# A change to a kernel

A Trainium2 kernel in raw Bass. Each change is traced through the code before it is run; then its result is given, and at the end why.

## The inputs

From the reference program:

~~~python
kernel_name = 'mk_gnn_resnorm_d2_gnn_r8_bf14f5'
~~~

The reference program's inputs, by name, type and shape:

~~~text
x: float32 [1250, 512]
src: int32 [21250]
dst: int32 [21250]
edge_attr_4: float32 [21250, 4]
L0_gnn_Ws_self: float32 [3, 512, 512]
L0_gnn_Ws_neigh: float32 [3, 512, 512]
L0_gnn_bs: float32 [3, 512]
L1_gnn_mesh_nfeat: float32 [40962, 512]
L1_gnn_emb_W0: float32 [4, 512]
L1_gnn_emb_b0: float32 [512]
L1_gnn_emb_W1: float32 [512, 512]
L1_gnn_emb_b1: float32 [512]
L1_gnn_emb_g: float32 [512]
L1_gnn_emb_b: float32 [512]
L1_gnn_edge_W0: float32 [1536, 512]
L1_gnn_edge_b0: float32 [512]
L1_gnn_edge_W1: float32 [512, 512]
L1_gnn_edge_b1: float32 [512]
L1_gnn_edge_g: float32 [512]
L1_gnn_edge_beta: float32 [512]
L1_gnn_node_W0: float32 [1024, 512]
L1_gnn_node_b0: float32 [512]
L1_gnn_node_W1: float32 [512, 512]
L1_gnn_node_b1: float32 [512]
L1_gnn_node_g: float32 [512]
L1_gnn_node_beta: float32 [512]
~~~

## The kernel

This version passes the check below. Parts that the changes do not touch are left out, as marked.

~~~python
from collections import namedtuple
from contextlib import ExitStack
import concourse.bass as bass
from concourse import mybir
F32 = mybir.dt.float32
F32R = mybir.dt.float32r
BF16 = mybir.dt.bfloat16
I32 = mybir.dt.int32
I16 = mybir.dt.int16
ALU = mybir.AluOpType
ACT = mybir.ActivationFunctionType
AX = mybir.AxisListType
ds = bass.ds
P = 128
N = 1250
E = 21250
D = 512
A4 = 4
KC = D // P
NB = 10
NPB = N // NB
EP, EC = 125, E // 125
TILES = (E + NB * P) // P
REC = 8
F_DST, F_SRC, F_DSTG, F_ATTR = 0, 1, 2, 3
STK = 32
EPS = 1e-5
SCAT = 17
COLS1 = 8 * SCAT
EVENTS = 2 * NB
RECIP_BITS = 20
RECIP = (1 << RECIP_BITS) // NPB + 1
# ... lines 33 to 39 stand in the diff
def product(pe, out, lhs, rhs, chunks):
    for i, k in enumerate(chunks):
        pe.matmul(out, lhs[0](k), rhs[0](k), start=(i == 0), stop=False, skip_group_check=True)
        pe.matmul(out, lhs[0](k), rhs[1](k), start=False, stop=False, skip_group_check=True)
        last = pe.matmul(out, lhs[1](k), rhs[0](k), start=False, stop=(i == len(chunks) - 1),
                         skip_group_check=True)
    return last
class Chain:
    def __init__(self, engine, sem):
        self.engine, self.sem, self.n = engine, sem, 0
    def after(self, ins):
        self.n += 1
        ins.then_inc(self.sem, 1)
        self.engine.wait_ge(self.sem, self.n)
def rows(vector):
    return vector.rearrange("(a n) -> a n", a=1)
def columns(vector):
    return vector.rearrange("(k p) -> p k", p=P)
def chunked(matrix):
    return matrix.rearrange("(k p) n -> p k n", p=P)
class Region:
    def __init__(self, nc, at, end):
        self.nc, self.at, self.end = nc, at, end
    def __call__(self, name, shape, dt=F32):
# ... lines 64 to 68 left out
        assert self.at <= self.end, (name, self.at, self.end)
        return tensor
SORT_AT, TEMP_AT, FOLD_AT, SBUF_END = 87296, 112128, 132864, 229344
SUMS_AT, LATE_AT, AGG_AT, U_AT, SPARE_AT = 24768, 90624, 104192, 179968, 220928
W_AT, OUT_AT = 70912, 91520
def layer0_tensors(nc):
    late = Region(nc, FOLD_AT, SBUF_END)
    k = {f"w_hi{i}": late(f"b_w_hi{i}", [P, KC, D], F32R) for i in range(2)}
    k.update({f"w_lo{i}": late(f"b_w_lo{i}", [P, KC, D], F32R) for i in range(2)})
    k["bias0"] = late("b_bias0", [P, D])
    for i in range(2):
        k[f"hc{i}"] = late(f"b_hc{i}", [NPB, D])
        k[f"ht_hi{i}"] = late(f"b_ht_hi{i}", [P, KC, P], F32R)
        k[f"ht_lo{i}"] = late(f"b_ht_lo{i}", [P, KC, P], F32R)
    k["u_hi"], k["u_lo"] = late("b_u_hi", [NPB, NB, D], F32R), late("b_u_lo", [NPB, NB, D], F32R)
    k["part2"] = Region(nc, SPARE_AT, SBUF_END)("a_part2", [P, TILES, REC])
# ... lines 85 to 88 left out
    for name in ("degree_at", "degree_runs"):
        k[name] = places[NB]("ab_" + name, [P, EVENTS])
    return k
def phase_a(nc, ctx, t, scratch, keep):
    sort, temp, hot, fold = (Region(nc, at, end) for at, end in (
        (SORT_AT, TEMP_AT), (TEMP_AT, FOLD_AT), (TEMP_AT, FOLD_AT), (FOLD_AT, SBUF_END)))
    def named(region):
        return lambda name, shape, dt=F32: region("a_" + name, shape, dt)
    sb, tmp, fd = named(sort), named(temp), named(fold)
    def sem(name):
        semaphores.append(nc.alloc_semaphore("a_" + name))
        return semaphores[-1]
    semaphores = []
    bank = [ctx.enter_context(nc.psum_tensor(f"a_bank{i}", [P, 512], F32)) for i in range(8)]
    src_i, dst_i = tmp("src_i", [EP, EC], I32), tmp("dst_i", [EP, EC], I32)
    attr_in = tmp("attr_in", [EP, EC * A4])
    where = tmp("where", [EP, EC])
    scaled, bucket = (tmp(n, [EP, EC], I32) for n in ("scaled", "bucket"))
    zero = tmp("zero", [EP, EC])
    mask, scan = tmp("mask", [EP, NB, EC]), tmp("scan", [EP, NB, EC])
    hot_src = [hot(f"a_hot_src{i}", [P, NB * P], BF16) for i in range(GROUP)]
    hot_dst = [hot(f"a_hot_dst{i}", [P, P], BF16) for i in range(GROUP)]
# ... lines 111 to 117 stand in the diff
    full_i, event_end = sb("full_i", [P, NB], I32), sb("event_end", [P, EVENTS], I32)
    event_at, jump = sb("event_at", [P, EVENTS]), sb("jump", [P, EVENTS])
    part_no = sb("part_no", [P, 2])
    slot_i, slot_lo, slot_hi = (sb(n, [EP, EC], I32) for n in ("slot_i", "slot_lo", "slot_hi"))
    row_i = sb("row_i", [EP, EC], I32)
    record = sb("record", [EP, EC, REC])
    tiles_f, ends, starts = (sb(n, [P, NB]) for n in ("tiles_f", "ends", "starts"))
    counts_i = sb("counts_i", [P, NB], I32)
    tile_no, tile_bucket = sb("tile_no", [P, TILES + 1]), sb("tile_bucket", [P, TILES + 1])
    tile_step, tile_flag = sb("tile_step", [P, TILES]), sb("tile_flag", [P, TILES])
    before, ones = sb("before", [P, P]), sb("ones", [P, P])
    pads = sb("pads", [P, TILES * REC])
    stage_row = [sb(f"stage_row{i}", [EP, SCAT], I32) for i in range(2)]
    stage_rec = [sb(f"stage_rec{i}", [EP, SCAT, REC]) for i in range(2)]
    vecs = [sb(f"vecs_{i}", [P, 3, KC]) for i in range(2)]
    cols = [sb(f"cols_{i}", [P, 4, KC]) for i in range(2)]
    shift_sum = sb("shift_sum", [P, KC])
    mean = sb("mean", [P, 2, KC])
# ... lines 136 to 153 left out
        sem(n) for n in ("dst_in", "src_in", "attrs_in", "weights_in", "vecs_in"))
    attr_ok = sem("attr_ok")
    pool_const, dve_const = sem("pool_const"), sem("dve_const")
    pads_out, pads2_out, dve_chain = sem("pads_out"), sem("pads2_out"), sem("dve_chain")
    totals_ok, totals_mm, rows_ok, tables_ok = (sem(n) for n in ("totals_ok", "totals_mm", "rows_ok", "tables_ok"))
    staged, tick = sem("staged"), sem("tick")
    scattered = [sem(f"scattered{i}") for i in range(2)]
    scattered2 = [sem(f"scattered2_{i}") for i in range(2)]
    part2_in, recs_ok = sem("part2_in"), sem("recs_ok")
    columns_turned, columns_ok, fields_mm = sem("columns_turned"), sem("columns_ok"), sem("fields_mm")
    recs_in, next_in = sem("recs_in"), sem("next_in")
    centred, turned, turned_out, gains_ok, bias_mm, cols_ok = (
        sem(n) for n in ("centred", "turned", "turned_out", "gains_ok", "bias_mm", "cols_ok"))
    job_mm, job_copied, job_out_ok, square_mm = (sem(n) for n in ("job_mm", "job_copied", "job_out_ok", "square_mm"))
    row_out_ok = sem("row_out_ok")
    job_out = [sem(f"job_out{i}") for i in range(2)]
    mesh_in = [sem(f"mesh_in{i}") for i in range(2)]
    mesh_stored = [sem(f"mesh_stored{i}") for i in range(2)]
    mesh_turned, mesh_t_ok, mesh_mm, mesh_ok = (sem(n) for n in ("mesh_turned", "mesh_t_ok", "mesh_mm", "mesh_ok"))
# ... lines 173 to 192 stand in the diff
               ("edge_shift", cols[0][:, 2], w0a), ("node_r1", cols[0][:, 1], wnb),
               ("node_r2", cols[1][:, 1], wnb), ("node_count", shift_sum, wnb)]
    NJ = len(matrices) * KC
    ctx.callback(nc.all_engine_barrier)
    ctx.callback(lambda: nc.clear_and_free_semaphores(semaphores))
    block = ctx.enter_context(nc.Block())
    @block.sync
    def _(sp):
        sp.dma_start(dst_i[:], t["dst"].rearrange("(p j) -> p j", p=EP)).then_inc(dst_in, 16)
        sp.dma_start(src_i[:], t["src"].rearrange("(p j) -> p j", p=EP)).then_inc(src_in, 16)
        sp.dma_start(attr_in[:], t["edge_attr_4"].rearrange("(p j) a -> p (j a)", p=EP)).then_inc(attrs_in, 16)
        sp.wait_ge(dve_const, 3)
        sp.dma_start(scratch["records"].rearrange("(p t) f -> p (t f)", p=P), pads[:]).then_inc(pads_out, 16)
        sp.dma_start(w1[0][:], chunked(t["L1_gnn_emb_W1"])).then_inc(weights_in, 16)
        sp.dma_start(w1[1][:], chunked(t["L1_gnn_edge_W1"])).then_inc(weights_in, 16)
        sp.dma_start(w0a[:], chunked(t["L1_gnn_edge_W0"][0:D, :])).then_inc(weights_in, 16)
        sp.dma_start(w0b[:], chunked(t["L1_gnn_edge_W0"][D:2 * D, :])).then_inc(weights_in, 16)
        sp.dma_start(wnb[:], chunked(t["L1_gnn_node_W0"][D:2 * D, :])).then_inc(weights_in, 16)
# ... lines 211 to 221 left out
        sp.dma_start(scratch["records2"].rearrange("(p t) f -> p t f", p=P), k["part2"][:]).then_inc(pads2_out, 16)
        for j in range(NJ):
            name, i = matrices[j // KC][0], j % KC
            sp.wait_ge(job_out_ok, j + 1)
            sp.dma_start(scratch[name][i * P:(i + 1) * P, :], jobs_out[j % 2][:]).then_inc(job_out[j % 2], 16)
        for r in range(len(vectors)):
            sp.wait_ge(row_out_ok, r + 1)
            sp.dma_start(rows(scratch[vectors[r][0]]), rows_out[r % 2][:]).then_inc(job_out[r % 2], 16)
        with sp.Fori(0, NB // 2 - 1) as i:
            for u in range(2):
                sp.wait_ge(mesh_turned, 2 * i + u + 1)
                move_rows(sp, mesh[u][:], node_rows(t["L1_gnn_mesh_nfeat"], 2 * i + 2 + u), mesh_in[u])
            for u in range(2):
                sp.wait_ge(mesh_ok, 2 * i + u + 1)
                move_rows(sp, node_rows(scratch["mesh_table"], 2 * i + u), mesh_out[u][:], mesh_stored[u])
        for u in range(2):
            n = NB - 2 + u
            sp.wait_ge(mesh_ok, n + 1)
            move_rows(sp, node_rows(scratch["mesh_table"], n), mesh_out[u][:], mesh_stored[u])
        sp.dma_start(bias0[:], rows(t["L0_gnn_bs"][0]).broadcast_to([P, D])).then_inc(bias_in, 16)
        sp.wait_ge(w_lo_ok, 2)
        sp.dma_start(w[0][:], chunked(t["L0_gnn_Ws_self"][1])).then_inc(w_next, 16)
        sp.dma_start(w[1][:], chunked(t["L0_gnn_Ws_neigh"][1])).then_inc(w_next, 16)
# ... lines 245 to 262 stand in the diff
        pool.iota(src_grid[:], [[NPB, NB], [1, P]], base=0, channel_multiplier=0).then_inc(pool_const, 1)
        pool.iota(tile_no[:], [[1, TILES + 1]], base=0, channel_multiplier=0,
                  allow_small_or_imprecise_dtypes=True).then_inc(pool_const, 1)
        pool.iota(part_no[:], [[P, 2]], base=0, channel_multiplier=1,
                  allow_small_or_imprecise_dtypes=True).then_inc(pool_const, 1)
        pool.iota(k["grid"][:], [[1, P]], base=0, channel_multiplier=0,
                  allow_small_or_imprecise_dtypes=True).then_inc(pool_const, 1)
        pool.wait_ge(dve_const, 2)
        pool.affine_select(out=k["ident"][:], in_=k["ident"][:], compare_op=ALU.not_equal, fill=1.0, base=0,
                           pattern=[[-1, P]], channel_multiplier=1).then_inc(pool_const, 1)
        pool.affine_select(out=before[:], in_=before[:], compare_op=ALU.is_gt, fill=0.0, base=0,
                           pattern=[[1, P]], channel_multiplier=-1).then_inc(pool_const, 1)
        def stage(u, j, fixed, table, landed):
            at = slice((2 * j + u) * SCAT, (2 * j + u + 1) * SCAT) if fixed else ds((2 * j + u) * SCAT, SCAT)
            if not isinstance(j, int) or j:
                pool.wait_ge(scattered[u], j * (16 * SCAT))
                pool.sem_inc(tick, 1)
            pool.tensor_copy(stage_row[u][:], row_i[:, at]).then_inc(staged, 1)
            pool.tensor_copy(stage_rec[u][:], record[:, at, :]).then_inc(staged, 1)
            pool.wait_ge(staged, (2 * j + u + 1) * 2)
            if not fixed:
                pool.sem_inc(tick, 1)
            for c in range(SCAT):
                pool.indirect_dma_start(table, bass.IndirectOffsetOnAxis(ap=stage_row[u][:, c:c + 1], axis=0),
                                        stage_rec[u][:, c, :], None).then_inc(landed[u], 16)
        pool.memset(k["part2"][:], 0.0).then_inc(pool_const, 1)
        pool.wait_ge(attrs_in, 16)
        pool.tensor_copy(record[:, :, F_ATTR:F_ATTR + A4], attr_in[:].rearrange("p (j a) -> p j a", a=A4)).then_inc(attr_ok, 1)
        pool.wait_ge(attr_ok, 1)
        pool.wait_ge(pads_out, 16)
        pool.wait_ge(rows_ok, 1)
        for u in range(2):
            stage(u, 0, True, scratch["records"], scattered)
        pool.wait_ge(rows_ok, 2)
        with pool.Fori(1, COLS1 // (2 * SCAT)) as j:
            for u in range(2):
                stage(u, j, False, scratch["records"], scattered)
        pool.wait_ge(rows_ok, 3)
        pool.wait_ge(pads2_out, 16)
        for u in range(2):
            stage(u, COLS1 // (2 * SCAT), True, scratch["records2"], scattered2)
# ... lines 304 to 309 stand in the diff
        dve.memset(k["ident"][:], 0.0).then_inc(dve_const, 1)
        dve.memset(before[:], 1.0).then_inc(dve_const, 1)
        chain.after(dve.memset(pads[:], 0.0))
        dve.memset(pads[:].rearrange("p (t f) -> p t f", f=REC)[:, :, F_DST:F_DST + 1], -1.0).then_inc(dve_const, 1)
        dve.memset(ones[:], 1.0).then_inc(dve_const, 1)
        dve.memset(ones16[:], 1.0).then_inc(dve_const, 1)
        dve.memset(zeros16[:], 0.0).then_inc(dve_const, 1)
        dve.memset(zero[:], 0.0)
        dve.memset(record[:, :, F_ATTR + A4:], 0.0)
        dve.memset(k["half"][:], -0.5)
        dve.memset(k["zeros"][:], 0.0)
        dve.wait_ge(dst_in, 16)
        chain.after(dve.tensor_scalar(scaled[:], dst_i[:], float(RECIP), None, ALU.mult))
        chain.after(dve.tensor_scalar(bucket[:], scaled[:], RECIP_BITS, None, ALU.logical_shift_right))
        for c in range(NB):
            last = dve.tensor_scalar(mask[:, c, :], bucket[:], float(c), None, ALU.is_equal)
        chain.after(last)
        for c in range(NB):
# ... lines 328 to 330 left out
        dve.tensor_scalar(totals[:, 0:NB], scan[:, :, COLS1 - 1], 1.0, None, ALU.add)
        dve.tensor_scalar(totals[:, NB:], scan[:, :, EC - 1], 1.0, None, ALU.add).then_inc(totals_ok, 1)
# ... lines 333 to 335 left out
        chain.after(dve.scalar_tensor_tensor(out=record[:, :, F_DST], in0=bucket[:], scalar=-float(NPB), in1=dst_i[:],
                                             op0=ALU.mult, op1=ALU.add))
        dve.tensor_scalar(record[:, COLS1:, F_DST], record[:, COLS1:, F_DST], 1.0, None, ALU.add)
# ... lines 339 to 342 left out
        chain.after(dve.tensor_tensor_scan(out=ends[:], data0=tiles_f[:], data1=k["zeros"][:, 0:NB],
                                           initial=0.0, op0=ALU.add, op1=ALU.add))
        chain.after(dve.tensor_tensor(starts[:], ends[:], tiles_f[:], ALU.subtract))
        chain.after(dve.scalar_tensor_tensor(out=offset[:], in0=starts[0:EP, :], scalar=float(P), in1=bank[0][0:EP, 0:NB],
                                             op0=ALU.mult, op1=ALU.add))
        def rows_of(part, offset):
            for c in range(NB):
                last = dve.scalar_tensor_tensor(out=scan[:, c, part], in0=scan[:, c, part], scalar=offset[:, c:c + 1],
                                                in1=mask[:, c, part], op0=ALU.add, op1=ALU.mult)
# ... lines 352 to 356 left out
            chain.after(dve.scalar_tensor_tensor(out=row_i[:, part], in0=slot_lo[:, part], scalar=float(TILES),
                                                 in1=slot_hi[:, part], op0=ALU.mult, op1=ALU.add))
            dve.sem_inc(rows_ok, 1)
        rows_of(slice(0, 2 * SCAT), offset)
        rows_of(slice(2 * SCAT, COLS1), offset)
# ... lines 362 to 365 left out
        chain.after(dve.scalar_tensor_tensor(out=offset2[:], in0=starts[0:EP, :], scalar=float(P), in1=offset2[:],
                                             op0=ALU.mult, op1=ALU.add))
        rows_of(slice(COLS1, EC), offset2)
        dve.wait_ge(weights_in, 80)
        dve.wait_ge(vecs_in, 96)
        for i in range(2):
            chain.after(dve.tensor_reduce(mean[:, i, :], w1[i][:], AX.X, ALU.add))
            chain.after(dve.tensor_scalar(mean[:, i, :], mean[:, i, :], 1.0 / D, None, ALU.mult))
# ... lines 374 to 377 left out
        dve.sem_inc(centred, 1)
        dve.wait_ge(bias_mm, 1)
        chain.after(dve.tensor_scalar(bsum[:], bank[2][:, 0:2], 1.0 / D, None, ALU.mult))
        for i in range(2):
            chain.after(dve.tensor_scalar(vecs[i][:, 0, :], vecs[i][:, 0, :], bsum[:, i:i + 1], None, ALU.subtract))
            dve.tensor_scalar(cols[i][:, 0, :], vecs[i][:, 0, :], 2.0, None, ALU.mult)
            dve.tensor_tensor(cols[i][:, 1, :], vecs[i][:, 0, :], vecs[i][:, 1, :], ALU.mult)
            dve.tensor_copy(cols[i][:, 2, :], vecs[i][:, 2, :])
            dve.tensor_tensor(cols[i][:, 3, :], vecs[i][:, 0, :], vecs[i][:, 0, :], ALU.mult)
        dve.tensor_tensor(shift_sum[:], vecs[0][:, 2, :], vecs[1][:, 2, :], ALU.add).then_inc(cols_ok, 1)
        for i in range(2):
            for o in range(KC):
                dve.wait_ge(turned, KC * i + o + 1)
                chain.after(dve.tensor_copy(w1t[i][:, o, :], bank[4 + o][:]))
                dve.sem_inc(turned_out, 1)
                last = dve.tensor_scalar(w1gt[i][:, o, :], w1t[i][:, o, :], vecs[i][:, 1, o:o + 1], None, ALU.mult)
# ... lines 394 to 399 left out
        chain.after(dve.memset(tile_bucket[:, TILES:], float(NB)))
        chain.after(dve.tensor_tensor(tile_step[:], tile_bucket[:, 1:], tile_bucket[:, :TILES], ALU.subtract))
        chain.after(dve.scalar_tensor_tensor(out=tile_flag[:], in0=tile_bucket[:, :TILES], scalar=1.0, in1=tile_step[:],
                                             op0=ALU.add, op1=ALU.mult))
        dve.tensor_copy(k["tile_last"][:], tile_flag[:])
        dve.tensor_scalar(k["tile_bucket1"][:], tile_bucket[:, :TILES], 1.0, None, ALU.add)
# ... lines 406 to 409 left out
        chain.after(dve.tensor_tensor(rest[:], tiles_f[:], full[:], ALU.subtract))
        dve.tensor_tensor_scan(out=full_ends[:], data0=full[:], data1=k["zeros"][:, 0:NB], initial=0.0,
                               op0=ALU.add, op1=ALU.add)
        chain.after(dve.tensor_tensor_scan(out=rest_ends[:], data0=rest[:], data1=k["zeros"][:, 0:NB], initial=0.0,
                                           op0=ALU.add, op1=ALU.add))
        dve.tensor_copy(event_at[:, 0:NB], full_ends[:])
        chain.after(dve.tensor_scalar(event_at[:, NB:], rest_ends[:], full_ends[:, NB - 1:NB], None, ALU.add))
        dve.tensor_scalar(event_end[:], event_at[:], 1.0, None, ALU.add)
        dve.tensor_copy(jump[:, 0:NB - 1], rest[:, 0:NB - 1])
        dve.tensor_copy(jump[:, NB:EVENTS - 1], full[:, 1:NB])
        chain.after(dve.tensor_tensor(jump[:, NB - 1:NB], full[:, 0:1], full_ends[:, NB - 1:NB], ALU.subtract))
        chain.after(dve.tensor_tensor(jump[:, NB - 1:NB], jump[:, NB - 1:NB], rest_ends[:, NB - 2:NB - 1], ALU.subtract))
        dve.tensor_copy(order[:], tile_no[:, 0:TILES])
        chain.after(dve.memset(event[:], 1.0))
        for c in range(EVENTS - 1):
            dve.tensor_scalar(step_by[:], tile_no[:, 0:TILES], event_at[:, c:c + 1], jump[:, c:c + 1], ALU.is_ge, ALU.mult)
            chain.after(dve.scalar_tensor_tensor(out=event[:], in0=tile_no[:, 0:TILES], scalar=event_at[:, c:c + 1],
                                                 in1=event[:], op0=ALU.is_ge, op1=ALU.add))
# ... lines 428 to 434 stand in the diff
            if not fixed:
                dve.wait_ge(mesh_stored[u], (n - u) * (MOVED // 2))
            dve.wait_ge(mesh_mm, n + 1)
            dve.tensor_copy(mesh_out[u][:], bank[6 + u][0:NPB, :]).then_inc(mesh_ok, 1)
        for u in range(2):
            mesh_copy(u, u, True)
        for i in range(2):
            dve.wait_ge(w_hi_ok, i + 1)
            dve.tensor_tensor(w_lo[i][:], w[i][:], w_hi[i][:].bitcast(F32), ALU.subtract).then_inc(w_lo_ok, 1)
        with dve.Fori(1, NB // 2) as i:
            for u in range(2):
                mesh_copy(2 * i + u, u, False)
        def low(n):
            u = n % 2
            dve.wait_ge(ht_hi_ok, n + 1)
            if n >= 2:
                dve.wait_ge(prod_mm, n - 1)
            dve.tensor_tensor(ht_lo[u][:, :, 0:NPB], spread(turn_bank[u]), ht_hi[u][:, :, 0:NPB].bitcast(F32),
                              ALU.subtract).then_inc(ht_lo_ok, 1)
        def copy_columns(n):
            dve.wait_ge(columns_turned, n)
            blocks = bank[6][:].rearrange("p (f c n) -> p f c n", f=2, c=2)
            to = columns_t[:].rearrange("p (f c) n -> p f c n", f=2)
            dve.tensor_copy(to[:, :, 0, :], blocks[:, :, 0, :])
            dve.tensor_copy(to[0:TILES - P, :, 1, :], blocks[0:TILES - P, :, 1, :]).then_inc(columns_ok, 1)
        def copy_fields(n, first):
            dve.wait_ge(fields_mm, n)
            chain.after(dve.tensor_copy(fields[:, :, first:], bank[7][:].rearrange("p (f n) -> p f n", f=2)[:, :, first:TILES]))
# ... lines 463 to 478 left out
        def field(n, f):
            return fields[:, f, n:n + 1] if isinstance(n, int) else fields[:, f, ds(n, 1)]
        def one_hot(n, u):
            if not isinstance(n, int) or n >= GROUP:
                dve.wait_ge(count_mm[2], n - GROUP + 2)
            dve.tensor_scalar(hot_src[u][:], src_grid[:], field(n, 0), None, ALU.is_equal)
            dve.tensor_scalar(hot_dst[u][:], dst_grid[:], field(n, 1), None, ALU.is_equal).then_inc(hot_ok, 1)
        for u in range(GROUP):
            one_hot(u, u)
        with dve.Fori(1, SECOND) as i:
            for u in range(GROUP):
                one_hot(GROUP * i + u, u)
        dve.wait_ge(part2_in, 16)
        dve.tensor_tensor(recs[:], recs[:], k["part2"][:], ALU.add).then_inc(recs_ok, 1)
        for u in range(GROUP):
            one_hot(GROUP * SECOND + u, u)
        copy_columns(2)
        for u in range(GROUP):
            one_hot(GROUP * (SECOND + 1) + u, u)
        copy_fields(2, GROUP * (SECOND + 2))
        with dve.Fori(SECOND + 2, GROUPS) as i:
# ... lines 500 to 502 left out
    def _(act):
        for j in range(NJ):
# ... lines 505 to 508 left out
            if name.startswith("square"):
                for c in range(KC):
                    to = slice(c * P, (c + 1) * P)
                    last = act.activation(jobs_out[j % 2][:, to], bank[j % 2][:, to], ACT.Copy, scale=1.0 if c == i else 2.0)
# ... lines 513 to 536 left out
        with act.Fori(1, NB // 2) as i:
# ... lines 538 to 555 left out
        act.wait_ge(tables_ok, 1)
        for c in range(EVENTS):
            done = act.value_load(event_end[0:1, c:c + 1], min_val=1, max_val=TILES + 1) if c < EVENTS - 1 else TILES + 1
            if c == NB:
                act.wait_ge(w_next_lo, 2)
            to = k["adj"][:, c, :] if c < NB else k[f"adj_more{c - NB}"][:]
            for b in range(3):
                lo, hi = b * 512, min((b + 1) * 512, NB * P)
                act.wait_ge(count_mm[b], done)
                last = act.activation(to[:, lo:hi], bank[b][:, 0:hi - lo], ACT.Copy)
# ... lines 566 to 569 left out
                last.then_inc(copied_out[b], 1)
    @block.tensor
    def _(pe):
# ... lines 573 to 593 left out
        for j in range(NJ):
            _, left, right = matrices[j // KC]
# ... lines 596 to 602 left out
        for r in range(len(vectors)):
            _, left, right = vectors[r]
# ... lines 605 to 630 left out
        with pe.Fori(1, NB // 2) as i:
# ... lines 632 to 642 left out
        blocks = ((0, P), (P, TILES - P))
        def turn_columns():
            for f, name in enumerate((F_SRC, F_DST)):
                for c, (first, width) in enumerate(blocks):
                    last = pe.transpose(bank[6][0:width, (2 * f + c) * P:(2 * f + c + 1) * P],
                                        recs[:, first:first + width, name], k["ident"][:])
            last.then_inc(columns_turned, 1)
        def place_fields(n):
            pe.wait_ge(columns_ok, n)
            for f in range(2):
                for c, (first, width) in enumerate(blocks):
                    last = pe.matmul(bank[7][:, f * 2 * P:f * 2 * P + TILES], columns_t[0:width, 2 * f + c, :],
# ... lines 655 to 664 left out
                pe.wait_ge(recs_in, 16)
                pe.wait_ge(mesh_ok, NB)
                turn_columns()
            pe.wait_ge(ht_lo_ok, n + 1)
            if n == 0:
                pe.wait_ge(w_lo_ok, 2)
            if n >= 2:
                pe.wait_ge(self_ok, n - 1)
                pe.wait_ge(u_lo_ok, n - 1)
            left = (lambda c: ht_hi[u][:, c, 0:NPB], lambda c: ht_lo[u][:, c, 0:NPB])
            for b, j in ((self_bank, 0), (neigh_bank, 1)):
                last = product(pe, b[u][0:NPB, :], left, (lambda c: w_hi[j][:, c, :], lambda c: w_lo[j][:, c, :]), range(KC))
            last.then_inc(prod_mm, 1)
        pe.wait_ge(tables_ok, 1)
        place_fields(1)
        pe.wait_ge(self_ok, NB)
        pe.wait_ge(u_lo_ok, NB)
        pe.matmul(bank[3][:], zeros16[:, 0:P], zeros16[:], start=True, stop=False, skip_group_check=True)
# ... lines 683 to 692 stand in the diff
                if b == 2:
# ... lines 694 to 716 stand in the diff
def tile_of(tensor, n):
    return tensor[:, n, :] if isinstance(n, int) else tensor[:, ds(n, 1), :].rearrange("p a b -> p (a b)")
PARTS = (slice(0, NPB - NPB % 16), slice(NPB - NPB % 16, NPB))
def move_rows(sp, to, source, landed):
    for part in PARTS:
        sp.dma_start(to[part, :], source[part, :]).then_inc(landed, 16)
MOVED = 16 * len(PARTS)
def node_rows(matrix, n):
    return matrix[n * NPB:(n + 1) * NPB, :] if isinstance(n, int) else matrix[ds(n * NPB, NPB), :]
LAYERS = 3
HEAD = 3
OUT_BUFS, X_BUFS = 3, 6
EARLY = 2
EXACT = 4096
def phase_b(nc, ctx, t, scratch, keep):
    all_at, agg_at = Region(nc, SORT_AT, AGG_AT), Region(nc, AGG_AT, FOLD_AT)
    def sb(name, shape, dt=F32):
# ... lines 734 to 736 left out
    def sem(name):
        return ctx.enter_context(nc.semaphore("b_" + name))
# ... lines 739 to 752 left out
    most, many, many_i, ones = sb("most", [P, 1]), sb("many", [P, 2]), sb("many_i", [1, 2], I32), sb("ones", [P, 2])
# ... lines 754 to 762 left out
        sem(n) for n in ("hc_ok", "turned", "ht_hi_ok", "ht_lo_ok", "prod_mm"))
# ... lines 764 to 775 left out
    edges = phase_c(nc, ctx, t, scratch, keep, bank, layers)
# ... lines 777 to 782 left out
    def _(sp):
# ... lines 784 to 795 left out
        sp.dma_start(bias2[:], rows(scratch["edge_shift"]).broadcast_to([P, D])).then_inc(bias_in, 16)
# ... lines 797 to 803 left out
        for i in range(NB):
            sp.wait_ge(u_lo_ok, NB * LAST + i + 1)
            u = i % OUT_BUFS
            if i < HEAD:
                move_rows(sp, node_rows(scratch["dst_head"], i), out[u][:, 1, :], head_stored[i])
            move_rows(sp, node_rows(scratch["node_own"], i), out[u][:, 0, :], stored[u])
            move_rows(sp, node_rows(scratch["dst_table"], i), out[u][:, 1, :], stored[u])
            edges.sync_early(sp, i)
        for i in range(NB):
            move_rows(sp, node_rows(scratch["x1"], i), h[:, i, :], x1_stored)
# ... lines 814 to 817 left out
    def _(pool):
        for i in range(NB):
            pool.wait_ge(var_ok, i + 1)
            pool.sem_inc(tick, 1)
# ... lines 822 to 824 left out
    def _(dve):
# ... lines 826 to 847 left out
        def mix(q, i):
# ... lines 849 to 851 left out
            dve.scalar_tensor_tensor(out=mixed[u][:], in0=sum_bank[u][0:NPB, :], scalar=inv_degree[:, n:n + 1],
                                     in1=h[:, n, :], op0=ALU.mult, op1=ALU.add).then_inc(mixed_ok, 1)
        def normalise(first):
            pair = (first, first + 1)
# ... lines 856 to 862 left out
            for i in pair:
                dve.wait_ge(stats_ok, i + 1)
                dve.sem_inc(tick, 1)
# ... lines 866 to 869 left out
            for i in pair:
                dve.wait_ge(dev_ok, i + 1)
                dve.tensor_scalar(h[:, node(LAST, i), :], mixed[i % 2][:], moments[i % 2][:, 0:1], dev[i % 2][:, 1:2],
                                  ALU.subtract, ALU.mult).then_inc(h_ok, 1)
# ... lines 874 to 903 left out
        dve.tensor_tensor(degree_runs[:, 1:], k["degree_at"][:, 1:], k["degree_at"][:, 0:EVENTS - 1],
# ... lines 905 to 938 left out
    def _(act):
# ... lines 940 to 988 left out
    def _(pe):
# ... lines 990 to 1029 left out
        inexact = pe.value_load(many_i[0:1, 0:1], min_val=0, max_val=P)
# ... lines 1031 to 1044 left out
def phase_c(nc, ctx, t, scratch, keep, bank, layers):
    late, agg, rows_at, u_zone, fold = (Region(nc, at, end) for at, end in (
# ... lines 1047 to 1049 left out
    sb_late, sb_agg, sb_rows, sb, sb_fold = (named(r) for r in (late, agg, rows_at, u_zone, fold))
    def sem(name):
        return ctx.enter_context(nc.semaphore("c_" + name))
# ... lines 1053 to 1063 left out
    node_at = sb("node_at", [P, TILES, 2], I32)
    dst_in, fresh = sb("dst_in", [P, TILES]), sb("fresh", [P, TILES])
    stack = sb("stack", [P, GROUP, STK])
    attr_hi = sb("attr_hi", [P, GROUP, A4], F32R)
    at_nodes = [sb(f"at_nodes{i}", [P, 2], I32) for i in range(4)]
# ... lines 1069 to 1080 left out
    hot = [sb_fold(f"hot{i}", [P, P], F32R) for i in range(4)]
# ... lines 1082 to 1104 left out
    rp_hi_ok, rp_lo_ok, rh_hi_ok, rh_lo_ok, hot_ok = (sem(n) for n in ("rp_hi_ok", "rp_lo_ok", "rh_hi_ok", "rh_lo_ok", "hot_ok"))
    sums_mm, sums_read, sums_left, sum_now_ok = sem("sums_mm"), sem("sums_read"), sem("sums_left"), sem("sum_now_ok")
    def steps(engine, step):
# ... lines 1108 to 1110 left out
        with engine.Fori(1, GROUPS // 2 - 1) as i:
# ... lines 1112 to 1114 left out
        for v in range(2):
            for u in range(GROUP):
                step(GROUPS - 2 + v, v, u)
    def short_steps(engine, step):
        for u in range(GROUP):
            step(0, 0, u)
        with engine.Fori(1, GROUPS - 1) as i:
            for u in range(GROUP):
                step(i, 0, u)
        for u in range(GROUP):
            step(GROUPS - 1, 0, u)
    def at(tensor, n, width=1):
        return tensor[:, n:n + width] if isinstance(n, int) else tensor[:, ds(n, width)]
    def exists(n):
        return not isinstance(n, int) or 0 <= n < TILES
# ... lines 1130 to 1132 left out
    def sync_matrix(sp, i):
        to = staging[:] if i == 2 else m_lo[i][:].bitcast(F32)
        sp.dma_start(to, chunked(scratch[mats[i]])).then_inc(mat_in[i], 16)
# ... lines 1136 to 1142 left out
    def sync_early(sp, i):
# ... lines 1144 to 1149 left out
        if 3 <= i < 6:
            sp.dma_start(bias[:, i - 3, :], rows(scratch[biases[i - 3]]).broadcast_to([P, D])).then_inc(bias_in, 16)
# ... lines 1152 to 1159 left out
    def sync(sp):
        sp.wait_ge(split_ok, 3)
        sp.wait_ge(layers.x1_stored, MOVED * NB)
        for i, m in enumerate((scratch["fold_node1"], scratch["fold_node2"], t["L1_gnn_node_W1"])):
            sp.dma_start(k[f"node_mat{i}"][:], chunked(m)).then_inc(next_in, 16)
        sp.wait_ge(next_in, 48)
    def gpsimd(pool):
        def build_stack(g):
            rec = k["recs"][:, g * GROUP:(g + 1) * GROUP, :] if isinstance(g, int) else k["recs"][:, ds(g * GROUP, GROUP), :]
            attr = rec[:, :, F_ATTR:F_ATTR + A4]
            if not isinstance(g, int) or g:
                pool.wait_ge(stack_turned, g)
                pool.sem_inc(tick, 1)
            pool.tensor_copy(attr_hi[:], attr).then_inc(attr_hi_ok, 1)
            pool.wait_ge(attr_hi_ok, g + 1)
            pool.sem_inc(tick, 1)
# ... lines 1176 to 1178 left out
        def gather(n, u):
            if not isinstance(n, int) or n >= 4:
                pool.wait_ge(h_ok, n - 3)
                pool.sem_inc(tick, 1)
            pool.tensor_copy(at_nodes[u][:], node_at[:, n, :] if isinstance(n, int)
                             else node_at[:, ds(n, 1), :].rearrange("p a b -> p (a b)")).then_inc(at_ok, 1)
            pool.wait_ge(at_ok, n + 1)
            pool.sem_inc(tick, 1)
            pool.indirect_dma_start(from_src[u][:], None, scratch["mesh_table"],
                                    bass.IndirectOffsetOnAxis(ap=at_nodes[u][:, 0:1], axis=0)).then_inc(src_in[u], 16)
        def gather_onto(n, u):
            head = isinstance(n, int) and n < HEAD
            if isinstance(n, int) and n == 0:
                for stored in layers.head_stored:
                    pool.wait_ge(stored, MOVED)
            if isinstance(n, int) and n == HEAD:
# ... lines 1195 to 1197 left out
            pool.sem_inc(tick, 1)
            pool.indirect_dma_start(from_src[u][:], None, scratch["dst_head" if head else "dst_table"],
                                    bass.IndirectOffsetOnAxis(ap=at_nodes[u][:, 1:2], axis=0),
                                    compute_op=ALU.add).then_inc(dst_rows_in[u], 16)
        def deviation2(n, u):
# ... lines 1203 to 1205 left out
            pool.sem_inc(tick, 1)
            if not isinstance(n, int) or n >= 4:
                pool.wait_ge(sums_mm, n - 3)
                pool.sem_inc(tick, 1)
            pool.tensor_copy(dev_parts[u][:, 0:4], dev[u][:]).then_inc(parts_hi_ok, 1)
            pool.wait_ge(parts_hi_ok, n + 1)
            pool.sem_inc(tick, 1)
            pool.tensor_tensor(dev_parts[u][:, 4:8], dev[u][:], dev_parts[u][:, 0:4].bitcast(F32), ALU.subtract).then_inc(parts_ok, 1)
        def step(i, v, u):
            n = GROUP * i + u
            if exists(n + 3) and not (isinstance(n, int) and n == 0):
# ... lines 1217 to 1233 left out
        deviation2(TILES - 1, 3)
# ... lines 1235 to 1238 left out
    def vector_early(dve, i):
# ... lines 1240 to 1249 left out
        if i == 1:
# ... lines 1251 to 1256 left out
            dve.tensor_scalar(fresh[:, 1:], k["tile_last"][:, 0:TILES - 1], 0.0, None, ALU.is_equal).then_inc(w0_zero, 1)
# ... lines 1258 to 1271 left out
    def vector(dve):
        def add_r(n):
            dve.wait_ge(sums_mm, n + 1)
            need(dve, sum_now_ok, n)
            dve.scalar_tensor_tensor(out=sum_now[:], in0=sum_now[:], scalar=at(fresh, n), in1=tile_r,
                                     op0=ALU.mult, op1=ALU.add).then_inc(sum_now_ok, 1)
        def low_rh(n, u):
            dve.wait_ge(rh_hi_ok, n + 1)
            need(dve, sums_mm, n - 1)
            dve.scalar_tensor_tensor(out=rh_lo[u % 2][:], in0=h[u % 2][:], scalar=dev[u][:, 1:2], in1=rh_hi[u % 2][:].bitcast(F32),
                                     op0=ALU.mult, op1=ALU.subtract).then_inc(rh_lo_ok, 1)
            dve.tensor_scalar(hot[u][:], k["grid"][:], at(dst_in, n), None, ALU.is_equal).then_inc(hot_ok, 1)
        def leave(n):
            last = dve.value_load(at(k["tile_last"][0:1, :], n), min_val=0, max_val=NB)
            with dve.If(last > 0):
                b = nc.s_assert_within(last - 1, 0, NB - 1)
                dve.wait_ge(sum_now_ok, n + 1)
                dve.sem_inc(tick, 1)
# ... lines 1290 to 1295 left out
        def variance2(n, u):
            dve.wait_ge(var2_mm, n + 1)
            dve.tensor_tensor_reduce(var2_bank[:], var2_bank[:], h[u % 2][:], 1.0 / D, k["floor"][:, 1:2],
                                     ALU.mult, ALU.add, var[u][:, 1:2]).then_inc(var2_ok, 1)
# ... lines 1300 to 1306 left out
        def step(i, v, u):
            n = GROUP * i + u
            if exists(n - 3):
                add_r(n - 3)
                if isinstance(n, int) and n == 3:
# ... lines 1312 to 1315 left out
            dve.tensor_tensor_reduce(var1_bank[:], var1_bank[:], p[u % 2][:], 1.0 / D, k["floor"][:, 0:1],
                                     ALU.mult, ALU.add, var[u][:, 0:1]).then_inc(var1_ok, 1)
# ... lines 1318 to 1325 left out
            if isinstance(n, int) and n == 0:
# ... lines 1327 to 1330 left out
            dve.scalar_tensor_tensor(out=rp_lo[u][:], in0=p[u % 2][:], scalar=dev[u][:, 0:1], in1=rp_hi[u][:].bitcast(F32),
                                     op0=ALU.mult, op1=ALU.subtract).then_inc(rp_lo_ok, 1)
            dve.wait_ge(edge_mm, n + 1)
            dve.wait_ge(dst_rows_in[u], (n - u) * 4 + 16)
            dve.scalar_tensor_tensor(out=from_src[u][:], in0=edge_bank[:], scalar=dev[u][:, 0:1], in1=from_src[u][:],
                                     op0=ALU.mult, op1=ALU.add).then_inc(z_ok, 1)
# ... lines 1337 to 1339 left out
        last = TILES - 1
# ... lines 1341 to 1393 left out
    def scalar(act):
# ... lines 1395 to 1402 left out
        def step(i, v, u):
# ... lines 1404 to 1411 left out
            if exists(n - 1):
                high_ht(n - 1, (u - 1) % 4)
                need(act, var2_ok, n - 1)
                if isinstance(n, int) and n == 1:
# ... lines 1416 to 1436 left out
        last = TILES - 1
# ... lines 1438 to 1472 left out
    def tensor(pe):
        def square(out, left, m):
            for c in range(KC):
                part = SQUARE_BLOCKS[c]
                to, high, low = (b.rearrange("p (k n) -> p k n", k=KC)[:, part, :] for b in (out[:], m_hi[m][:, c, :], m_lo[m][:, c, :]))
                pe.matmul(to, left[0][:, c, :], high, start=False, stop=False, skip_group_check=True)
                pe.matmul(to, left[0][:, c, :], low, start=False, stop=False, skip_group_check=True)
                last = pe.matmul(to, left[1][:, c, :], high, start=False, stop=(c == KC - 1), skip_group_check=True)
# ... lines 1481 to 1488 left out
        def variance2(n, u):
            if isinstance(n, int) and n == 0:
# ... lines 1491 to 1494 left out
        def sums(n, u):
            pe.wait_ge(rp_lo_ok, n + 1)
            pe.wait_ge(hot_ok, n + 1)
            pe.wait_ge(parts_ok, n + 1)
            pe.wait_ge(sums_left, pe.value_load(at(k["tile_bucket1"][0:1, :], n), min_val=1, max_val=NB))
            for bank, part in ((sum_p_bank, rp_hi[u]), (sum_p_bank, rp_lo[u]), (sum_h_bank, rh_hi[u % 2]), (sum_h_bank, rh_lo[u % 2])):
                pe.matmul(bank[:], hot[u][:], part[:], start=False, stop=False, skip_group_check=True)
            need(pe, sum_now_ok, n)
            pe.matmul(tile_r, hot[u][:], dev_parts[u][:], start=True, stop=True, skip_group_check=True).then_inc(sums_mm, 1)
        def step(i, v, u):
# ... lines 1505 to 1510 left out
            if isinstance(n, int) and n == 0:
# ... lines 1512 to 1522 left out
            if isinstance(n, int) and n == 0:
# ... lines 1524 to 1530 left out
            if isinstance(n, int) and n == 0:
# ... lines 1532 to 1535 left out
                pe.sem_inc(sums_left, 1)
# ... lines 1537 to 1547 left out
        last = TILES - 1
# ... lines 1549 to 1553 left out
def phase_d(nc, ctx, t, scratch, keep, out_dram):
# ... lines 1555 to 1557 left out
    def sem(name):
        return ctx.enter_context(nc.semaphore("d_" + name))
# ... lines 1560 to 1589 left out
        sem(n) for n in ("hidden_mm", "own_ok", "hidden_ok", "hidden_turned", "nt_hi_ok", "nt_lo_ok", "node_mm"))
    doubled, x2_ok, y_ok, y_step, var_ok, dev_ok, final_ok = (
        sem(n) for n in ("doubled", "x2_ok", "y_ok", "y_step", "var_ok", "dev_ok", "final_ok"))
# ... lines 1593 to 1596 left out
    def _(sp):
        def x1_load(n):
            if n >= 3:
                sp.wait_ge(x2_ok, n - 2)
            move_rows(sp, x1[n % 3][:], node_rows(scratch["x1"], n), x1_in[n % 3])
        move_rows(sp, own[0][:], node_rows(scratch["node_own"], 0), own_in[0])
        sp.wait_ge(zeroed, 1)
        for at in (0, 32, 64):
            for j, name in enumerate(("node_r1", "node_r2", "node_count")):
                sp.dma_start(rows_f[at + j:at + j + 1, 0, :], rows(scratch[name])).then_inc(fold_in, 16)
                if j < 2:
                    sp.dma_start(rows_f[at + 4 + j:at + 5 + j, 0, :], rows(scratch[name])).then_inc(fold_in, 16)
            if at < 64:
                sp.dma_start(rows_f[at:at + 1, 1, :], rows(t["L1_gnn_node_b1"])).then_inc(fold_in, 16)
        move_rows(sp, own[1][:], node_rows(scratch["node_own"], 1), own_in[1])
        for to, name in ((shift, "node_beta"), (gain, "node_g")):
            sp.dma_start(to[:], rows(t["L1_gnn_" + name]).broadcast_to([P, D])).then_inc(row_in, 16)
        for n in range(3):
            x1_load(n)
        for n in range(2, NB):
            move_rows(sp, own[n][:], node_rows(scratch["node_own"], n), own_in[n])
# ... lines 1618 to 1625 left out
    def _(pool):
# ... lines 1627 to 1635 left out
        def double(n):
# ... lines 1637 to 1639 left out
            pool.sem_inc(tick, 1)
            pool.tensor_tensor(x2[n % 2][:], x1[n % 3][:], x1[n % 3][:], ALU.add).then_inc(doubled, 1)
            pool.wait_ge(doubled, n + 1)
            pool.sem_inc(tick, 1)
# ... lines 1644 to 1652 left out
    def _(dve):
        chain = Chain(dve, y_step)
# ... lines 1655 to 1673 left out
        def measure(norm, rows_in):
            chain.after(dve.bn_stats(stats[norm][:, 0:6], rows_in))
            dve.sem_inc(tick, 1)
            chain.after(dve.bn_aggr(moments[norm][:, 0:2], stats[norm][:, 0:6]))
            dve.tensor_scalar(dev[norm][:, 0:1], moments[norm][:, 1:2], EPS, None, ALU.add).then_inc(var_ok, 1)
        def first_norm(n):
# ... lines 1680 to 1683 left out
            chain.after(dve.scalar_tensor_tensor(out=y[:], in0=node_bank[n % 2][0:NPB, :], scalar=moments[0][:, 0:1],
                                                 in1=gain[0:NPB, :], op0=ALU.subtract, op1=ALU.mult))
            dve.wait_ge(dev_ok, 2 * n + 1)
            dve.wait_ge(x2_ok, n + 1)
            chain.after(dve.scalar_tensor_tensor(out=y[:], in0=y[:], scalar=dev[0][:, 1:2], in1=x2[n % 2][:],
                                                 op0=ALU.mult, op1=ALU.add))
            dve.sem_inc(y_ok, 1)
        def second_norm(n):
            measure(1, y[:])
        def finish(n):
# ... lines 1694 to 1696 left out
            dve.tensor_scalar(final[n % 2][:], y[:], moments[1][:, 0:1], dev[1][:, 1:2],
                              ALU.subtract, ALU.mult).then_inc(final_ok, 1)
# ... lines 1699 to 1734 left out
    def _(act):
# ... lines 1736 to 1766 left out
    def _(pe):
# ... lines 1768 to 1831 left out
SCRATCH = {"records": (P * TILES, REC), "records2": (P * TILES, REC), "mesh_table": (N, D), "dst_table": (N, D), "dst_head": (HEAD * NPB, D), "x1": (N, D), "node_own": (N, D),
# ... lines 1833 to 1835 left out
KEEP = {"ident": ([P, P], F32), "grid": ([P, P], F32), "half": ([P, 1], F32), "zeros": ([P, 16], F32),
        "floor": ([P, 2], F32), "recs": ([P, TILES, REC], F32),
        "tile_last": ([P, TILES], I32), "tile_bucket1": ([P, TILES], I32),
        "bucket_end": ([P, NB], I32)}
# ... lines 1840 to 1843 left out
def build(nc, t, outs):
    with ExitStack() as whole:
        scratch = {n: nc.dram_tensor("s_" + n, list(s), F32, kind="Internal").ap() for n, s in SCRATCH.items()}
# ... lines 1847 to 1851 left out
        for phase in (phase_a, phase_b):
            with ExitStack() as ctx:
                phase(nc, ctx, t, scratch, keep)
        with ExitStack() as ctx:
            phase_d(nc, ctx, t, scratch, keep, outs[0])
# ... lines 1857 to 1875 left out
~~~

## The check

Each version is built for the chip and then run in the instruction-level simulator with its race detector on. The run must end, and the outputs must be finite and agree with the reference within bounds. A version can fail by a data race, a semaphore race, a deadlock, NaN or inf, wrong values, a read of memory that it has not written, or a refusal by the build. The simulator fills memory that was never written with NaN and refuses most reads of bytes that still belong to an earlier tile.

## Change 1, to the kernel above

~~~diff
--- before.py
+++ after.py
@@ -33,7 +33,7 @@
 assert all(n * RECIP >> RECIP_BITS == n // NPB for n in range(N)) and N * RECIP < 1 << 24
 GROUP = 4
 GROUPS = TILES // GROUP
-SECOND = 25
+SECOND, AHEAD, ALONE = 25, 3, 15
 assert (EP * COLS1 - NB * (P - 1)) // P >= GROUP * (SECOND + 2)
 SQUARE_BLOCKS = (slice(0, 3), slice(1, 4), slice(2, 4), slice(0, 4, 3))
 assert TILES % GROUP == 0 and EC % (2 * SCAT) == 0 and NPB * NB == N and EP * EC == E
@@ -111,7 +111,7 @@
     order, event, step_by = (hot(f"a_{n}", [P, TILES]) for n in ("order", "event", "step_by"))
     place = [hot(f"a_place{i}", [P, TILES]) for i in range(2)]
     columns_t, fields = hot("a_columns_t", [P, 4, P]), hot("a_fields", [P, 2, TILES])
-    event1 = hot("a_event1", [P, TILES], I32)
+    events_packed = hot("a_events_packed", [P, GROUPS], I32)
     totals, offset, offset2 = sb("totals", [EP, 2 * NB]), sb("offset", [EP, NB]), sb("offset2", [EP, NB])
     counts1, full, rest, full_ends, rest_ends = (
         sb(n, [P, NB]) for n in ("counts1", "full", "rest", "full_ends", "rest_ends"))
@@ -173,20 +173,21 @@
     hot_ok = sem("hot_ok")
     count_mm = [sem(f"count_mm{b}") for b in range(3)]
     copied_out = [sem(f"copied_out{b}") for b in range(3)]
-    gate = [[sem(f"gate{b}_{i}") for i in range(2)] for b in range(3)]
+    gate = [[sem(f"gate{b}_{i}") for i in range(GROUP)] for b in range(3)]
+    late_gate = [{i: sem(f"late_gate{b}_{i}") for i in (1, 3)} for b in range(3)]
     bias_in, w_hi_ok, w_lo_ok, hc_ok, hc_turned, ht_hi_ok, ht_lo_ok = (
         sem(n) for n in ("bias_in", "w_hi_ok", "w_lo_ok", "hc_ok", "hc_turned", "ht_hi_ok", "ht_lo_ok"))
     prod_mm, self_ok, u_hi_ok, u_lo_ok = (sem(n) for n in ("prod_mm", "self_ok", "u_hi_ok", "u_lo_ok"))
     w_next, bias_next, w_next_hi, w_next_lo = (sem(n) for n in ("w_next", "bias_next", "w_next_hi", "w_next_lo"))
     def spread(b):
         return b[:].rearrange("p (k n) -> p k n", k=KC)[:, :, 0:NPB]
-    def open_gates(engine, first, end):
-        with engine.Fori(first, end) as i:
-            for u in range(2):
-                before1 = engine.value_load(event1[0:1, ds(2 * i + u, 1)], min_val=1, max_val=EVENTS)
-                for b in range(3):
-                    engine.wait_ge(copied_out[b], before1)
-                    engine.sem_inc(gate[b][u], 1)
+    def open_gates(engine, g, gate, members):
+        word = engine.value_load(events_packed[0:1, ds(g, 1)], min_val=1, max_val=(1 << 24) - 1)
+        for u in members:
+            before1 = (word >> (6 * u)) & 63
+            for b in range(3):
+                engine.wait_ge(copied_out[b], before1)
+                engine.sem_inc(gate[b][u], 1)
     matrices = [("square1", w1t[0], w1t[0]), ("fold_edge", w1gt[0], w0a), ("square2", w1t[1], w1t[1]),
                 ("fold_node1", w1gt[0], wnb), ("fold_node2", w1gt[1], wnb)]
     vectors = [("lin1", cols[0][:, 0], w1t[0]), ("fold_edge_b", cols[0][:, 1], w0a), ("lin2", cols[1][:, 0], w1t[1]),
@@ -245,18 +246,22 @@
         for u in range(2):
             sp.wait_ge(scattered[u], 16 * COLS1 // 2)
         sp.dma_start(recs[:], scratch["records"].rearrange("(p t) f -> p t f", p=P)).then_inc(recs_in, 16)
+        sp.wait_ge(tables_ok, 1)
+        for g in range(AHEAD):
+            open_gates(sp, g, gate, range(GROUP))
         sp.wait_ge(self_ok, NB)
         sp.dma_start(bias0[:], rows(t["L0_gnn_bs"][1]).broadcast_to([P, D])).then_inc(bias_next, 16)
+        with sp.Fori(AHEAD, ALONE) as g:
+            open_gates(sp, g, gate, range(GROUP))
+        for u in range(2):
+            sp.wait_ge(scattered2[u], 16 * (EC - COLS1) // 2)
+        sp.dma_start(k["part2"][:], scratch["records2"].rearrange("(p t) f -> p t f", p=P)).then_inc(part2_in, 16)
+        with sp.Fori(ALONE, GROUPS) as g:
+            open_gates(sp, g, gate, range(0, GROUP, 2))
         for u in range(2):
             sp.wait_ge(job_out[u], 16 * (NJ // 2) + 16 * ((len(vectors) + 1 - u) // 2))
             sp.wait_ge(mesh_stored[u], MOVED * NB // 2)
         sp.wait_ge(bias_next, 16)
-        sp.wait_ge(tables_ok, 1)
-        open_gates(sp, 0, TILES // 4)
-        for u in range(2):
-            sp.wait_ge(scattered2[u], 16 * (EC - COLS1) // 2)
-        sp.dma_start(k["part2"][:], scratch["records2"].rearrange("(p t) f -> p t f", p=P)).then_inc(part2_in, 16)
-        open_gates(sp, TILES // 4, TILES // 2)
     @block.gpsimd
     def _(pool):
         pool.iota(dst_grid[:], [[1, P]], base=0, channel_multiplier=0).then_inc(pool_const, 1)
@@ -304,6 +309,8 @@
         for i in range(2):
             pool.wait_ge(w_next_hi, i + 1)
             pool.tensor_tensor(w_lo[i][:], w[i][:], w_hi[i][:].bitcast(F32), ALU.subtract).then_inc(w_next_lo, 1)
+        with pool.Fori(ALONE, GROUPS) as g:
+            open_gates(pool, g, late_gate, range(1, GROUP, 2))
     @block.vector
     def _(dve):
         chain = Chain(dve, dve_chain)
@@ -428,7 +435,13 @@
             chain.after(dve.tensor_tensor(order[:], order[:], step_by[:], ALU.add))
         for c in range(2):
             dve.tensor_scalar(place[c][:], order[:], part_no[:, c:c + 1], None, ALU.is_equal)
-        dve.tensor_copy(event1[:], event[:]).then_inc(tables_ok, 1)
+        quarters = event[:].rearrange("p (g u) -> p g u", u=GROUP)
+        for u in range(GROUP - 1, 0, -1):
+            to = quarters[:, :, u - 1]
+            chain.after(dve.scalar_tensor_tensor(out=to, in0=quarters[:, :, u], scalar=64.0, in1=to, op0=ALU.mult, op1=ALU.add))
+        for b in range(3):
+            dve.sem_inc(copied_out[b], 1)
+        dve.tensor_copy(events_packed[:], quarters[:, :, 0]).then_inc(tables_ok, 1)
         dve.wait_ge(square_mm, 1)
         dve.tensor_scalar(k["floor"][:], bank[3][:, 0:2], 1.0 / D, EPS, ALU.mult, ALU.add).then_inc(dve_const, 1)
         def mesh_copy(n, u, fixed):
@@ -683,10 +696,10 @@
         for b in range(3):
             pe.matmul(bank[b][:], zeros16[:, 0:P], zeros16[:], start=True, stop=False,
                       skip_group_check=True).then_inc(count_mm[b], 1)
-        def count(n, u):
-            pe.wait_ge(hot_ok, n + 1)
+        def count(g, u, late=False):
+            pe.wait_ge(hot_ok, GROUP * g + u + 1)
             for b, blocks in enumerate((range(4), range(4, 8), range(8, NB))):
-                pe.wait_ge(gate[b][u % 2], n // 2 + 1 if isinstance(n, int) else (n - u % 2 + 2) // 2)
+                pe.wait_ge(late_gate[b][u] if late and u % 2 else gate[b][u], g + 1 - ALONE if late and u % 2 else g + 1)
                 for s in blocks:
                     last = pe.matmul(bank[b][:, (s % 4) * P:(s % 4 + 1) * P], hot_src[u][:, s * P:(s + 1) * P], hot_dst[u][:],
                                      start=False, stop=False, skip_group_check=True)
@@ -694,23 +707,24 @@
                     last = pe.matmul(bank[3][:, 0:2], hot_dst[u][:], ones16[:], start=False, stop=False,
                                      skip_group_check=True)
                 last.then_inc(count_mm[b], 1)
-        for b in range(3):
-            pe.sem_inc(copied_out[b], 1)
         for u in range(GROUP):
-            count(u, u)
-        with pe.Fori(1, SECOND) as i:
+            count(0, u)
+        with pe.Fori(1, ALONE) as g:
             for u in range(GROUP):
-                count(GROUP * i + u, u)
+                count(g, u)
+        with pe.Fori(ALONE, SECOND) as g:
+            for u in range(GROUP):
+                count(g, u, True)
         for u in range(2 * GROUP):
-            count(GROUP * SECOND + u, u % GROUP)
+            count(SECOND + u // GROUP, u % GROUP, True)
             if u == 0:
                 pe.wait_ge(recs_ok, 1)
                 turn_columns()
             if u == GROUP + 1:
                 place_fields(2)
-        with pe.Fori(SECOND + 2, GROUPS) as i:
+        with pe.Fori(SECOND + 2, GROUPS) as g:
             for u in range(GROUP):
-                count(GROUP * i + u, u)
+                count(g, u, True)
 def need(engine, sem, value):
     if not isinstance(value, int) or value > 0:
         engine.wait_ge(sem, value)
~~~

### Trace

1. Hunks in order.
- Constants gain AHEAD=3 and ALONE=15.
- `event1` [P,176] I32 becomes `events_packed` [P,44] I32 in the hot region.
- `gate` grows to four semaphores per bank. `late_gate` adds two per bank, for members 1 and 3.
- `open_gates` now loads one packed word per group and unpacks it.
- SP's gate opening moves earlier and is split at g=3 and g=15. The part2 load follows g=14. The job_out, mesh_stored and bias_next waits come last.
- Pool opens odd-member gates for g=15..43 at its end.
- DVE packs `event` and gives each `copied_out[b]` its first increment.
- PE's `count` takes (g, u, late). PE's own `copied_out` increments go away.

2. Constants: TILES = 22530//128 = 176, GROUPS = 44, EVENTS = 20. `event` starts at 1.0 and is raised by at most 19 comparisons, so values lie in 1..20 and fit 6 bits. Packing runs u=3, 2, 1: q2 += 64·q3, then q1 += 64·q2, then q0 += 64·q1. The word is e0 + 64·e1 + 4096·e2 + 262144·e3. With all at 20 it is 20·266305 = 5326100, below 2^24. The Trainium skill gives DVE arithmetic as fp32, exact below 2^24, so no bit is lost. `(word >> (6*u)) & 63` returns e_u, in the same order as packed.

3. Is the packing ordered on DVE? Each step reads what the previous step wrote, and the Trainium skill warns that the pipeline drain does not make a same-engine read-after-write safe. Each step is wrapped in `chain.after`, which increments and waits, the last before `dve.tensor_copy(events_packed[:], quarters[:, :, 0])`. The event loop before it also ends in chained writes. `out` equals `in1` at identical strided addresses, and in0 is a disjoint set, so there is no shifted overlap. The order is closed by those waits.

4. Space and legality. `events_packed` takes 176 bytes a partition against 704 and begins where `event1` did, so the hot region shrinks. All DVE operands are SBUF fp32, and the conversion to int32 is of exact integers. The lines between the event tensors and the `event1` replacement show no other reader of `event`.

5. Does the moved first increment of `copied_out` let a matmul run before the banks are zeroed? The counts and the zeroing matmuls are all on PE, and the zeroing ones are issued first. MATMULs start and complete in program order, so opening a gate early cannot overtake them.

6. Can `copied_out` be met by the wrong increment? DVE increments before the tensor_copy that carries `tables_ok`. ACT passes `act.wait_ge(tables_ok, 1)` before any copy, so its increments start from 1. Value e therefore still means e-1 copies have finished. The old ordering went through PE; the new one is fixed by tables_ok.

7. SP on the first trips. It waits `tables_ok` and opens g=0,1,2, so tiles 0..11. Each word load follows the tensor_copy's completion. If a small first bucket makes an early tile carry event 2, SP waits for ACT's first copy. That copy needs PE's counts, which need self_ok and u_lo_ok at NB. SP has already issued bias0 and recs for those products, and the mesh stores that stand before them. What remains behind SP is the next bias, part2 and the final waits. Printed layer-0 lines do not use the next bias.

8. Does tables_ok itself need something later on SP? On DVE it precedes `mesh_copy`. SP has already waited `mesh_ok` up to NB when it reaches the new wait, so the increment is already behind it.

9. Waits that no longer stand before any gate: job_out, mesh_stored and bias_next. Do they guard the count banks or hot tensors? The job outputs and mesh_out are SBUF sources of DMAs, while a gate guards PSUM banks 0..3 against ACT's copies. Still, ACT's `k["adj"]` destinations could overlie those SBUF sources, and their placement is left out. However ACT did not wait for SP's gates before its first copy in the printed lines: tile 0's gate did hold PE, and so ACT's `count_mm` wait, behind SP's DMAs. This is therefore a real loss of transitive ordering, unless the omitted ACT or PE lines order it.

10. Following that: the first store into adj needs counts of the first run, so it comes after self_ok NB and u_lo_ok NB. jobs_out, rows_out and mesh_out addresses are in lines left out, as is `places`. No printed overlap exists, so this remains a risk and not a fault.

11. Gate counts. For g=0..14 SP increments all four members. PE waits g+1: 1 at g=0, 8 at g=7, 15 at g=14. For g≥15, even members continue on SP, 16 to 44. Odd members use late_gate, with waits g+1-15: 1 at g=15, 11 at g=25, 29 at g=43; Pool's 44-15 = 29 trips match. The unrolled pair covers g=25 for u=0..3 and g=26 for u=4..7, with `u % GROUP` as the member. `hot_ok` waits 4g+u+1, reaching 176 at the last tile. Each gate has a single incrementing engine.

12. Does Pool read `events_packed` safely with no `tables_ok` wait? It first waits `w_next_hi` and rewrites w_lo, which PE's layer-0 products read. Safe rewriting implies those products finished. They need `ht_lo_ok`, and DVE issues `low` after the tables_ok tensor_copy. DVE is strict FIFO and this code already treats a later DVE increment as covering earlier writes, as `chain.after(last)` over ten masks does. The producer of w_next_hi is left out, so the chain rests on w_lo's existing hazard being honoured.

13. Could Pool be late enough to deadlock? Its scatters need rows_ok and pads, both early. The w_next_lo increments precede its gates, so ACT's wait at c == NB is met without late gates. If w_next_hi needed an event copy beyond tile 59, a cycle would form. The printed wait at c == NB does not show such a dependence, and the producer is not printed.

14. Part2. SP waits scattered2 at 16·34/2 = 272, which is 17 scatters per slot. Pool issues these before its late gates. DVE needs part2_in only before tile 104's one-hots. SP issues the load after tile 59's gates, so nothing there waits on it in a circle. part2 begins at 220928, exactly where 88064 bytes from 132864 end, and runs to 226560, so an earlier load does not hit the layer-0 tensors.

15. Semaphores grow by 12, and the printed list stays under the 256 on the core, of which some are reserved. The new shift and mask are register expressions, with word bounds 1..2^24-1 covering every packed value. The Trainium skill says that bass expressions are lowered to register operations, but not how a shift or a mask is.

16. Weighing: packing, gate counts and the copied_out base all hold on every printed line. The riskiest new access is Pool's unguarded read of `events_packed`, closed through `pool.wait_ge(w_next_hi, i + 1)` and the product chain behind it. Next is the ordering lost with the mesh and job waits, for which no overlap is printed. The forecast is a pass.

Verdict before the run: it passes the check (chance of passing: 77 in 100).

### Result

The version passed the check. It also gave the right result on a Trainium2 chip.

## Why change 1 passed

A near version failed with a semaphore race:

~~~text
SemaphoreRace: Pool (I-875) increments semaphore 159:a_gate0_3 from 13 to 14 and is not ordered after PE (I-2783)'s wait for it >= 13, which can be met by SP (I-392) (incremented it to 13) and also by this update: on hardware the wait may pass after either.
~~~

From that version to this one (the hunks that bear on the fault; one other is left out):

~~~diff
--- before.py
+++ after.py
@@ -34,5 +34,5 @@
 GROUP = 4
 GROUPS = TILES // GROUP
-SECOND, ALONE = 25, 13
+SECOND, AHEAD, ALONE = 25, 3, 15
 assert (EP * COLS1 - NB * (P - 1)) // P >= GROUP * (SECOND + 2)
 SQUARE_BLOCKS = (slice(0, 3), slice(1, 4), slice(2, 4), slice(0, 4, 3))
@@ -175,4 +175,5 @@
     copied_out = [sem(f"copied_out{b}") for b in range(3)]
     gate = [[sem(f"gate{b}_{i}") for i in range(GROUP)] for b in range(3)]
+    late_gate = [{i: sem(f"late_gate{b}_{i}") for i in (1, 3)} for b in range(3)]
     bias_in, w_hi_ok, w_lo_ok, hc_ok, hc_turned, ht_hi_ok, ht_lo_ok = (
         sem(n) for n in ("bias_in", "w_hi_ok", "w_lo_ok", "hc_ok", "hc_turned", "ht_hi_ok", "ht_lo_ok"))
@@ -181,5 +182,5 @@
     def spread(b):
         return b[:].rearrange("p (k n) -> p k n", k=KC)[:, :, 0:NPB]
-    def open_gates(engine, g, members):
+    def open_gates(engine, g, gate, members):
         word = engine.value_load(events_packed[0:1, ds(g, 1)], min_val=1, max_val=(1 << 24) - 1)
         for u in members:
@@ -246,18 +247,20 @@
             sp.wait_ge(scattered[u], 16 * COLS1 // 2)
         sp.dma_start(recs[:], scratch["records"].rearrange("(p t) f -> p t f", p=P)).then_inc(recs_in, 16)
+        sp.wait_ge(tables_ok, 1)
+        for g in range(AHEAD):
+            open_gates(sp, g, gate, range(GROUP))
         sp.wait_ge(self_ok, NB)
         sp.dma_start(bias0[:], rows(t["L0_gnn_bs"][1]).broadcast_to([P, D])).then_inc(bias_next, 16)
+        with sp.Fori(AHEAD, ALONE) as g:
+            open_gates(sp, g, gate, range(GROUP))
+        for u in range(2):
+            sp.wait_ge(scattered2[u], 16 * (EC - COLS1) // 2)
+        sp.dma_start(k["part2"][:], scratch["records2"].rearrange("(p t) f -> p t f", p=P)).then_inc(part2_in, 16)
+        with sp.Fori(ALONE, GROUPS) as g:
+            open_gates(sp, g, gate, range(0, GROUP, 2))
         for u in range(2):
             sp.wait_ge(job_out[u], 16 * (NJ // 2) + 16 * ((len(vectors) + 1 - u) // 2))
             sp.wait_ge(mesh_stored[u], MOVED * NB // 2)
         sp.wait_ge(bias_next, 16)
-        sp.wait_ge(tables_ok, 1)
-        with sp.Fori(0, ALONE) as g:
-            open_gates(sp, g, range(GROUP))
-        for u in range(2):
-            sp.wait_ge(scattered2[u], 16 * (EC - COLS1) // 2)
-        sp.dma_start(k["part2"][:], scratch["records2"].rearrange("(p t) f -> p t f", p=P)).then_inc(part2_in, 16)
-        with sp.Fori(ALONE, GROUPS) as g:
-            open_gates(sp, g, range(0, GROUP, 2))
     @block.gpsimd
     def _(pool):
@@ -308,5 +311,5 @@
             pool.tensor_tensor(w_lo[i][:], w[i][:], w_hi[i][:].bitcast(F32), ALU.subtract).then_inc(w_next_lo, 1)
         with pool.Fori(ALONE, GROUPS) as g:
-            open_gates(pool, g, range(1, GROUP, 2))
+            open_gates(pool, g, late_gate, range(1, GROUP, 2))
     @block.vector
     def _(dve):
@@ -692,8 +697,8 @@
             pe.matmul(bank[b][:], zeros16[:, 0:P], zeros16[:], start=True, stop=False,
                       skip_group_check=True).then_inc(count_mm[b], 1)
-        def count(g, u):
+        def count(g, u, late=False):
             pe.wait_ge(hot_ok, GROUP * g + u + 1)
             for b, blocks in enumerate((range(4), range(4, 8), range(8, NB))):
-                pe.wait_ge(gate[b][u], g + 1)
+                pe.wait_ge(late_gate[b][u] if late and u % 2 else gate[b][u], g + 1 - ALONE if late and u % 2 else g + 1)
                 for s in blocks:
                     last = pe.matmul(bank[b][:, (s % 4) * P:(s % 4 + 1) * P], hot_src[u][:, s * P:(s + 1) * P], hot_dst[u][:],
@@ -703,13 +708,14 @@
                                      skip_group_check=True)
                 last.then_inc(count_mm[b], 1)
-        for b in range(3):
-            pe.sem_inc(copied_out[b], 1)
         for u in range(GROUP):
             count(0, u)
-        with pe.Fori(1, SECOND) as g:
+        with pe.Fori(1, ALONE) as g:
             for u in range(GROUP):
                 count(g, u)
+        with pe.Fori(ALONE, SECOND) as g:
+            for u in range(GROUP):
+                count(g, u, True)
         for u in range(2 * GROUP):
-            count(SECOND + u // GROUP, u % GROUP)
+            count(SECOND + u // GROUP, u % GROUP, True)
             if u == 0:
                 pe.wait_ge(recs_ok, 1)
@@ -719,5 +725,5 @@
         with pe.Fori(SECOND + 2, GROUPS) as g:
             for u in range(GROUP):
-                count(g, u)
+                count(g, u, True)
 def need(engine, sem, value):
     if not isinstance(value, int) or value > 0:
~~~

The easiest place to break is the point where the odd members' gates pass from SP to Pool at `ALONE`. In the near version, `ALONE` was 13 and both engines incremented the same `gate[b][u]`. SP opened all four members for g=0..12, then Pool ran `open_gates(pool, g, range(1, GROUP, 2))` on the same semaphores. PE waited `gate[b][u], g + 1`.

The message names `a_gate0_3`. SP raises it to 13, and Pool raises it from 13 to 14 without being ordered after PE's wait for 13 or after SP's increment to 13, so either engine's update can meet that wait. The deciding rule is the one behind the message: an increment by a second engine that a wait did not count, but that could also meet it in place of a counted one, must be ordered after that wait or after the increments that the wait counted.

This version gives Pool its own semaphores through `open_gates(pool, g, late_gate, range(1, GROUP, 2))`. PE selects `late_gate[b][u] if late and u % 2 else gate[b][u]`, with value `g + 1 - ALONE`. Odd gates stop at 15, all from SP; odd late gates run 1..29, all from Pool; even gates reach 44, all from SP. The loop split at `ALONE` passes `late` from g=15 on, so PE's waits follow the handover, and one engine increments each gate semaphore. The kernel before the change was protected because SP alone opened every gate.

The trace in hindsight. The forecast was right. Step 11 decided it: "Each gate has a single incrementing engine", with waits 1..15 on SP's gates for the odd members and 1..29 on Pool's late gates. One number in step 14 is false: DVE's `dve.wait_ge(part2_in, 16)` stands before `one_hot(GROUP * SECOND + u, u)`, so it comes before tile 100's one-hots and not only before tile 104's. The slip does not change that step's conclusion, because SP issues the load after tile 59's gates. Step 16 did not rank this handover as the risk; it named Pool's read of `events_packed`. The result settles that read and the ordering doubt of steps 9 and 10 as far as the simulator's run goes, and the right result on the chip was also observed. Steps 12 and 13 rested on the left-out producer of `w_next_hi`, and steps 9 and 10 on the left-out placement of `k["adj"]` and the job buffers.

To carry over. When a second engine takes over part of the increments of a counting semaphore, check that its first increment is ordered after the waits on the first engine's values or after the increments those waits counted, or that it has its own semaphore. With a separate semaphore, recount the wait values from the handover point.
